# A change to a kernel

A Trainium2 kernel in raw Bass. Each change is traced through the code before it is run; then its result is given, and at the end why.

## The inputs

From the reference program:

~~~python
kernel_name = 'mk_seq_postln_d1_jaxref_r8_22b81a'
_drawn_inputs = setup_inputs
def setup_inputs(seed: int=0):
    np.random.seed(seed)
    _w = jnp.asarray
    def _L0_attn_setup():
        import jax, jax.numpy as jnp
        import numpy as np
        DIM = 512
        N_HEADS = 32
        N_KV_HEADS = 8
        HEAD_DIM = DIM // N_HEADS
        N_REP = N_HEADS // N_KV_HEADS
        ROPE_BASE = 500000.0
        B, S = (2, 256)
        def _rope_cos_sin(seq_len, head_dim):
            inv_freq = 1.0 / ROPE_BASE ** (jnp.arange(0, head_dim, 2, dtype=jnp.float32) / head_dim)
            t = jnp.arange(seq_len, dtype=jnp.float32)
            freqs = jnp.outer(t, inv_freq)
            return (jnp.cos(freqs), jnp.sin(freqs))
        def _apply_rope(x, cos, sin):
            half = x.shape[-1] // 2
            x1, x2 = (x[..., :half], x[..., half:])
            return jnp.concatenate([x1 * cos - x2 * sin, x2 * cos + x1 * sin], axis=-1)
        key = jax.random.key(seed)
        k1, k2, k3 = jax.random.split(key, 3)
        x = jax.random.normal(k1, (B, S, DIM), dtype=jnp.float32)
        qkv_out = (N_HEADS + 2 * N_KV_HEADS) * HEAD_DIM
        w_qkv = jax.random.normal(k2, (qkv_out, DIM), dtype=jnp.float32) * DIM ** (-0.5)
        w_o = jax.random.normal(k3, (DIM, DIM), dtype=jnp.float32) * DIM ** (-0.5)
        return {'x': x, 'w_qkv': w_qkv, 'w_o': w_o}
    _L0_attn_in = _L0_attn_setup()
    def _L0_ffn_setup():
        import jax, jax.numpy as jnp
        import numpy as np
        B, S, D, O, E, R = (4, 256, 512, 512, 8, 16)
        SCALING = 32.0 / 16.0
        MAX_THRESHOLD = 0.125
        key = jax.random.key(seed)
        ks = jax.random.split(key, 8)
        return {'x': jax.random.normal(ks[0], (B, S, D), jnp.float32), 'W_base': jax.random.normal(ks[1], (O, D), jnp.float32) * (1.0 / np.sqrt(D)), 'b_base': jax.random.normal(ks[2], (O,), jnp.float32) * 0.02, 'W_gate': jax.random.normal(ks[3], (E, D), jnp.float32) * (1.0 / np.sqrt(D)), 'W_thr': jax.random.normal(ks[4], (D,), jnp.float32) * (1.0 / np.sqrt(D)), 'b_thr': jax.random.normal(ks[5], (1,), jnp.float32) * 0.02, 'A_w': jax.random.normal(ks[6], (E, R, D), jnp.float32) * (1.0 / np.sqrt(D)), 'B_w': jax.random.normal(ks[7], (E, O, R), jnp.float32) * (1.0 / np.sqrt(R))}
    _L0_ffn_in = _L0_ffn_setup()
    _d = {'L0_attn_x': _L0_attn_in['x'], 'L0_attn_w_qkv': _L0_attn_in['w_qkv'], 'L0_attn_w_o': _L0_attn_in['w_o'], 'L0_ffn_W_base': _L0_ffn_in['W_base'], 'L0_ffn_b_base': _L0_ffn_in['b_base'], 'L0_ffn_W_gate': _L0_ffn_in['W_gate'], 'L0_ffn_W_thr': _L0_ffn_in['W_thr'], 'L0_ffn_b_thr': _L0_ffn_in['b_thr'], 'L0_ffn_A_w': _L0_ffn_in['A_w'], 'L0_ffn_B_w': _L0_ffn_in['B_w']}
    _x0 = _d['L0_attn_x']
    _d['L0_attn_x'] = jax.random.normal(jax.random.fold_in(jax.random.key(seed), 1), (4, 256, 512), dtype=_x0.dtype)
    del _x0
    return _d
def setup_inputs(seed=0):
    import zlib
    import numpy as np
    out = dict(_drawn_inputs(seed))
    spreads = {}
    factors = {'L0_ffn_b_base': 5.53}
    for name, (base, spread) in spreads.items():
        noise = np.random.default_rng([zlib.crc32(name.encode()), seed]).standard_normal(out[name].shape)
        drawn = base * np.exp(spread * noise) if base else spread * noise
        out[name] = jnp.asarray(drawn.astype(out[name].dtype))
    for name, factor in factors.items():
        out[name] = (out[name] * factor).astype(out[name].dtype)
    return out
~~~

## The kernel

This version passes the check below. Parts that the changes do not touch are left out, as marked.

~~~python
from contextlib import ExitStack
import math
import concourse.bass as bass
from concourse import mybir
F32 = mybir.dt.float32
F32R = mybir.dt.float32r
BF16 = mybir.dt.bfloat16
F16 = mybir.dt.float16
ALU = mybir.AluOpType
ACT = mybir.ActivationFunctionType
AX = mybir.AxisListType
P = 128
B, S, D = 4, 256, 512
NT = S // P
KC = D // P
G, R, DH = 8, 4, 16
H = G * R
QK = (R + 1) * P
QKV = QK + G * DH
E, LR = 8, 16
AG = E * LR + E + 2
EPS = 1e-5
SCALING = 2.0
MAX_THRESHOLD = 0.125
SCALE = 1.0 / math.sqrt(DH)
Q_PARTS = (0, 1, 0, 1, 2, 0)
K_PARTS = (0, 0, 1, 1, 0, 2)
ROWS = 16 * len(Q_PARTS)
PAIRS = G // 2
QUAD = 2 * DH
UNITS = B * G
PCOLS = R * S + R * P
MASKED = -1e37
WARM_UP = 56
WAIT_WARM = 44
PROBS = 3
GROUP = 2
GROUPS = G // GROUP
V_RING = 3
LAG_ST, LAG_PV = 4, 5
STEPS = UNITS + LAG_PV
PLAN = {
    0: "q12.2 |", 1: "q12.3 |", 2: "q20.0 | q20.1", 3: "q20.2 q20.3 | q21.0", 4: "q21.1 | q21.2 q21.3", 5: "q22.0 | q22.1",
    6: "q22.2 | q22.3", 7: "| q30.0", 8: "q30.1 | q30.2", 9: "q30.3 | q31.0", 10: "q31.1 | q31.2", 11: "q31.3 w00.0 | w00.1",
    12: "w00.2 | w01.0", 13: "w01.1 |", 14: "w00.3 | w01.2", 15: "w01.3 | q32.0 q32.1", 16: "| q32.2 q32.3", 17: "y00 |",
    18: "y01 a00.0 | a00.1", 19: "a00.2 a00.3 | w10.0", 20: "w10.1 | w10.2", 21: "w11.0 w11.1 | w11.2",
    22: "h00 w10.3 |", 23: "h01 w11.3 | f00.0 f00.1", 24: "f00.2 f00.3 | f01.0", 25: "y10 f01.1 f01.2 | f01.3",
    26: "y11 a10.0 | a10.1", 27: "a10.2 a10.3 | w20.0", 28: "w20.1 | w20.2", 29: "w21.0 w21.1 | w21.2",
    30: "h10 w20.3 |", 31: "h11 w21.3 | f10.0 f10.1", 32: "f10.2 f10.3 f11.0 |", 33: "y20 f11.1 f11.2 f11.3 |",
    34: "y21 a20.0 a20.1 |", 35: "a20.2 a20.3 w30.0 w30.1 |", 36: "w30.2 w31.0 w31.1 w31.2 |",
    37: "w30.3 w31.3 f20.0 f20.1 f20.2 h20 f21.0 y30 f20.3 h21 a30.0 a30.1 y31 f21.1 a30.2 a30.3 f21.2 f21.3 "
        "f30.0 f30.1 f30.2 f30.3 f31.0 f31.1 f31.2 f31.3 h30 h31 |",
}
HEAD = (("qkv", 1, 0), ("qkv", 1, 1))
EVACUATED = {0: HEAD[1:]}
SPLIT_STEP = {(1, 0): 0, (1, 1): 1, (1, 2): 2, (2, 0): 6, (2, 1): 7, (2, 2): 8, (3, 0): 14, (3, 1): 15, (3, 2): 18}
FILL_STEP = {1: 3, 2: 11, 3: 20}
CHUNK_STEP = (2, 3, 4, 5, 6, 7, 8, 9, 10, 12)
X_HIGH_STEP, X_LOW_STEP = 4, 5
KINDS = {"q": "qkv", "w": "wo", "y": "yT", "a": "adapt", "f": "ffn", "h": "hT"}
X_TOK_STEP = (11, 17, 25, 33)
def build(nc, xT, x, wqkv, wo, wb, ag, bw, bbase, bthr, tab, out):
    ctx = ExitStack()
    with ctx:
        def sb(name, shape, dt):
            return ctx.enter_context(nc.sbuf_tensor(name, shape, dt))
        def sem(name):
            return ctx.enter_context(nc.semaphore(name))
        raw = sb("raw", [P, 3 * QKV], F32)
        s_buf, y_buf = (raw[:, i * NT * D:(i + 1) * NT * D].rearrange("p (t d) -> p t d", t=NT) for i in range(2))
        h_w = raw[:, 2 * NT * D:2 * NT * D + NT * E * LR].rearrange("p (t n) -> p t n", t=NT)
        wq = sb("wq", [P, 2, KC, QKV], F32R)
        wq_hi, wq_lo = wq[:, 0, :, :], wq[:, 1, :, :]
        spare_hi = wq_hi[:, :, :].rearrange("p k n -> p (k n)")
        wo_hi, wo_lo = (sb(n, [P, KC, D], F32R) for n in ("wo_hi", "wo_lo"))
# ... lines 76 to 125 left out
        score = [ctx.enter_context(nc.psum_tensor(f"score{i}", [P, 512], F32)) for i in range(2)]
        st = [ctx.enter_context(nc.psum_tensor(f"st{i}", [P, 512], F32)) for i in range(2)]
        o_ps = ctx.enter_context(nc.psum_tensor("o_ps", [P, 512], F32))
        accs = [ctx.enter_context(nc.psum_tensor(f"acc{i}", [P, 512], F32)) for i in range(2)]
        turn_ps = ctx.enter_context(nc.psum_tensor("turn", [P, 512], F32))
# ... lines 131 to 154 left out
        def s_of(b):
            return late_s if b % 2 else s_buf
        def y_of(b):
            return late_y if b % 2 else y_buf
        def yT_of(b):
            return late_yT if b % 2 else (yT_hi, yT_lo)
        def hT_of(b):
            return late_hT if b % 2 else (hT_hi, hT_lo)
        LN, EVAC = ("wo", "ffn"), ("qkv", "wo", "ffn")
        ACC, TURN = ("qkv", "wo", "adapt", "ffn"), ("max", "yT", "hT")
        def pieces(j, late):
            found = []
            for word in PLAN.get(j, "|").split("|")[late].split():
                name, _, q = word.partition(".")
                found.append(((KINDS[name[0]], int(name[1]), int(name[2])), int(q) if q else None))
            return found
        def turns(j, late):
            now = [task for task, q in pieces(j, late) if q is None]
            if not late and j % GROUP == 0 and 0 < j <= UNITS:
                now.insert(0, ("max", (j - 1) // G, (j // GROUP - 1) % GROUPS))
            return now
        def dense_of(j):
            return [task for late in (False, True) for task, q in pieces(j, late) if q == 3]
        def evacuated(j):
            return [*EVACUATED.get(j, ()), *dense_of(j - 1)]
# ... lines 180 to 182 left out
        def nth(task, kinds):
            return sum(t[0] in kinds for t in order[:order.index(task)])
        def starts(j, late):
            found = pieces(j, late)
            return [("value", t[1], 2) if (t[0], t[2], q) == ("qkv", 2, 2) else t for t, q in found
                    if q == 0 or (t[0], t[2], q) == ("qkv", 2, 2)]
# ... lines 189 to 199 left out
        def bank(task):
            return banks[task]
        def last_user(task):
            users = [t for t in begun if banks[t] is banks[task]]
            i = users.index(task)
            return users[i - 1] if i else None
# ... lines 206 to 214 left out
        def held(n):
            if n < first_chunks:
                place = (raw[:, 0:2 * S], raw[:, 2 * S:4 * S], raw[:, 4 * S:8 * S], x_tok[:, :, :].rearrange("p t d -> p (t d)"))[n]
                return place.rearrange("p (k n) -> p k n", n=S)
            return raw[:, slot(n) * QKV:slot(n) * QKV + chunks[n][1]]
        def slot(n):
            return (n - first_chunks) % 3
        def landed(n):
            return first_in[n] if n < first_chunks else raw_in[slot(n)]
        def arrived(n):
            return 16 if n < first_chunks else 16 * ((n - first_chunks) // 3 + 1)
        def turned_pair(n):
            if n == 0 or n > 2:
                return swapped[:, :], roped_cos[:, :]
            return prob[:, n - 1, 0:2 * S], prob[:, n - 1, 2 * S:4 * S]
        chunk_step = {n: CHUNK_STEP[n - first_chunks] for n in range(first_chunks, len(chunks))}
        def copies(b):
            return 2 * len(Q_PARTS) * (b // 2 + 1) + (Q_PARTS.count(0) if b % 2 == 0 else 0)
        block = ctx.enter_context(nc.Block())
        @block.sync
        def _(sp):
            def load_chunk(n):
                if n >= first_chunks:
                    sp.wait_ge(raw_lo, max(n - 2, first_chunks))
                sp.dma_start(held(n), chunks[n][0]).then_inc(landed(n), 16)
            def load_xT(b):
                if b:
                    sp.wait_ge(xT_lo_done, b)
                sp.dma_start(xT_raw[:, :, :], xT[b]).then_inc(xT_in, 16)
# ... lines 244 to 256 left out
            def fill_first(tasks, kinds):
                heads = slice(2 * tasks[0], 2 * tasks[-1] + 2)
                for n in kinds:
                    sp.wait_ge(part_done[n], 3 if n == 2 else tasks[-1] + 1)
                    for s in range(len(Q_PARTS)):
                        if Q_PARTS[s] == n:
                            q = q_aug[0][s:ROWS:len(Q_PARTS), :, :].rearrange("p (g r) t -> p g r t", r=R)
                            sp.dma_start(q[:, :, heads, :], part[n][:, heads, :]).then_inc(aug_in[0], 16)
            def fill_max(b, k):
                n = GROUPS * b + k
                sp.wait_ge(turn_free, nth(("max", b, k), TURN) + 1)
                for c in range(2):
                    sp.dma_start(q_aug[b % 2][ROWS + c:ROWS + c + 1, GROUP * R * k:GROUP * R * (k + 1), :],
                                 m_part[c][:, :]).then_inc(max_in[n % 2], 16)
            load_xT(0)
            for n in range(first_chunks):
                load_chunk(n)
            sp.dma_start(tables[:, :, :], tab).then_inc(tab_in, 16)
            load_xT(1)
            sp.dma_start(b_row[:, :], bbase).then_inc(small_in, 16)
            sp.dma_start(b_thr[:, :], bthr).then_inc(small_in, 16)
            fill_first((0,), (0,))
            load_xT(2)
            fill_first((1,), (0,))
            sp.wait_ge(part_done[0], 3)
            for s in range(2):
                sp.dma_start(k_aug[0][s:ROWS:len(K_PARTS), :, :], part[0][:, R, :]).then_inc(aug_in[0], 16)
            fill_first((0, 1), (1,))
            fill_first((0, 1), (2,))
            sp.dma_start(k_aug[0][K_PARTS.index(2):ROWS:len(K_PARTS), :, :], part[2][:, R, :]).then_inc(aug_in[0], 16)
            def store(b, t):
                sp.wait_ge(ln_done, nth(("ffn", b, t), LN) + 1)
                sp.dma_start(out[b][:, t, :], s_of(b)[:, t, :]).then_inc(stored[t], 16)
            for j in range(STEPS):
                for n in chunk_step:
                    if chunk_step[n] == j + 1:
                        load_chunk(n)
                for b in range(B):
                    if j == X_TOK_STEP[b]:
                        if b:
                            sp.wait_ge(acc_free, nth(("wo", b - 1, 1), EVAC) + 1)
                        sp.dma_start(x_tok[:, :, :], x[b]).then_inc(x_in, 16)
                for kind, b, t in turns(j, False):
                    if kind == "max":
                        fill_max(b, t)
                if j == 2:
                    load_xT(3)
                for b in range(1, B):
                    if j == FILL_STEP[b]:
# ... lines 306 to 308 left out
                for kind, b, t in dense_of(j - 2):
                    if kind == "ffn":
                        store(b, t)
            for kind, b, t in dense_of(STEPS - 1) + dense_of(STEPS):
                if kind == "ffn" and (b, t) != (B - 1, 1):
                    store(b, t)
            sp.wait_ge(last_done, 1)
# ... lines 316 to 319 left out
        def _(pe):
            def take(task, kinds, full, free):
                n = nth(task, kinds)
                if n:
                    pe.wait_ge(free, n)
            def three(dst, a_hi, a_lo, b_hi, b_lo, first, last):
                pe.matmul(dst, a_hi, b_hi, start=first, stop=False)
                pe.matmul(dst, a_hi, b_lo, start=False, stop=False)
                return pe.matmul(dst, a_lo, b_hi, start=False, stop=last)
            def bank_free(task):
                owner = last_user(task)
                if owner is None:
                    if task in tail:
                        pe.wait_ge(score_free, 3 * UNITS)
                elif owner[0] == "adapt":
                    pe.wait_ge(h_copied, owner[1] + 1)
                elif owner[0] == "value":
# ... lines 337 to 339 left out
            def dense_quarter(task, q):
# ... lines 341 to 344 left out
                if kind == "qkv":
                    x_hi, x_lo = x_home[b]
                    if q == 0 and t == 0:
                        pe.wait_ge(xT_hi_done, b + 1)
                        pe.wait_ge(xT_lo_done, b + 1)
                    if b == 0 and (q == 0 or (t, q) == (0, 1)):
                        pe.wait_ge(raw_hi, t + 1 + (t > 0 or q > 0))
                        pe.wait_ge(raw_lo, t + 1 + (t > 0 or q > 0))
                    if t < 2:
                        tile, ks, dst = 2 * t + q // 2, (2 * (q % 2), 2 * (q % 2) + 1), acc[:, (q // 2) * S:(q // 2 + 1) * S]
# ... lines 355 to 372 left out
                elif kind == "adapt":
                    tt = q // 2
                    pe.wait_ge(turn_free, nth(("yT", b, tt), TURN) + 1)
                    for k in (2 * (q % 2), 2 * (q % 2) + 1):
                        if b == 0 and q == 0:
# ... lines 378 to 380 left out
                else:
                    if q == 0 and b == 0 and t == 0:
                        pe.wait_ge(raw_lo, first_chunks + (KC if kind == "wo" else 2 * KC + 2))
                    if kind == "wo":
                        if t == 0:
# ... lines 386 to 389 left out
                    else:
                        if q == 0:
                            pe.wait_ge(turn_free, nth(("yT", b, t), TURN) + 1)
                        last = three(acc[:, :], yT_of(b)[0][:, t, q, :], yT_of(b)[1][:, t, q, :], wb_hi[:, q, :], wb_lo[:, q, :],
                                     q == 0, False)
                    if kind == "ffn" and q == KC - 1 and b < B - 1:
                        pe.wait_ge(turn_free, nth(("hT", b, t), TURN) + 1)
                        last = three(acc[:, :], hT_of(b)[0][:, t, :], hT_of(b)[1][:, t, :], bw_hi[:, :], bw_lo[:, :], False, True)
                if q == 3 and not (kind == "ffn" and b == B - 1):
                    last.then_inc(acc_full, 1)
            def adapters(t):
                pe.wait_ge(turn_free, nth(("hT", B - 1, t), TURN) + 1)
                three(bank(("ffn", B - 1, t))[:, :], late_hT[0][:, t, :], late_hT[1][:, t, :], bw_hi[:, :], bw_lo[:, :],
                      False, True).then_inc(acc_full, 1)
            def scores(u, n):
                b, g = divmod(u, G)
                if g == 0 and n == 0:
                    pe.wait_ge(aug_in[b % 2], 16 * copies(b))
                    if b == 0:
                        pe.wait_ge(consts, 3)
                q, k = q_aug[b % 2], k_aug[b % 2]
                t, heads = ((0, (0, 1, 2, 3)), (1, (0, 1)), (1, (2, 3)))[n]
                use = 3 * u + n
                if use >= 2:
                    pe.wait_ge(score_free, use - 1)
                width = (t + 1) * P
                for i, r in enumerate(heads):
                    pe.matmul(score[use % 2][:, i * width:(i + 1) * width],
                              q[0:ROWS, R * g + r, t * P:(t + 1) * P], k[0:ROWS, g, 0:width],
                              start=True, stop=False)
                    last = pe.matmul(score[use % 2][:, (i + 1) * width - P:(i + 1) * width],
                                     ident_b[:, :], mask_b[:, :], start=False, stop=True)
                last.then_inc(score_full, 1)
            def scores_t(u, n):
                b, g = divmod(u, G)
                if g % GROUP == 0 and n == 0:
                    pair = GROUPS * b + g // GROUP
                    pe.wait_ge(max_in[pair % 2], 32 * (pair // 2 + 1))
                if u == 0 and n == 0:
                    pe.wait_ge(ones, 2)
                    pe.wait_ge(acc_free, nth(("qkv", 1, 2), EVAC) + 1)
                if u == 0 and n == 1:
                    pe.wait_ge(v_step, 1)
                use = 3 * u + n
                if use >= 2:
                    pe.wait_ge(exp_done, use - 1)
                q, k = q_aug[b % 2], k_aug[b % 2]
                if n == 2:
                    last = pe.matmul(st[use % 2][:, :], k[:, g, P:S], q[:, R * g:R * g + R, P:S], start=True, stop=True)
                else:
                    last = pe.matmul(st[use % 2][:, :], k[:, g, 0:P], q[:, R * g + 2 * n:R * g + 2 * n + 2, :],
                                     start=True, stop=True)
                last.then_inc(st_full, 1)
            def values(u):
                b, g = divmod(u, G)
                odd = g % 2
                i = u % PROBS
                pe.wait_ge(masked, 2 * u + 2)
                if g == 0:
                    pe.wait_ge(v_step, max(b + 1, 2))
                if u == 0:
                    pe.wait_ge(consts, 5)
                if not odd and u:
                    pe.wait_ge(o_read, u // 2)
                early = prob[:, i, 0:R * S].rearrange("p (r q) -> p r q", r=R)
                late = prob[:, i, R * S:PCOLS].rearrange("p (r q) -> p r q", r=R)
                for kb in range(NT):
                    for r in range(R):
                        last = pe.matmul(o_ps[QUAD * r:QUAD * (r + 1), odd * S + kb * P:(odd + 1) * S],
                                         v_one[:, b % V_RING, kb, g, :], (late if kb else early)[:, r, :],
                                         start=(not odd and kb == 0), stop=True, skip_group_check=True)
                last.then_inc(pv_done, 1)
            def max_turn(b, k):
                take(("max", b, k), TURN, turn_full, turn_free)
                pe.wait_ge(score_free, 3 * GROUP * (GROUPS * b + k + 1))
                pe.transpose(turn_ps[0:NT * GROUP * R, 0:P], neg_max[:, (GROUPS * b + k) % 2, :, :].rearrange("p h t -> p (h t)"),
                             ident[:, :]).then_inc(turn_full, 1)
            def turn_rows(task, src, ready, count):
                take(task, TURN, turn_full, turn_free)
                pe.wait_ge(ready, count)
                for k in range(KC):
                    last = pe.transpose(turn_ps[:, k * P:(k + 1) * P], src[:, k * P:(k + 1) * P], ident[:, :])
                last.then_inc(turn_full, 1)
            def turn(task):
                kind, b, t = task
                if kind == "max":
                    max_turn(b, t)
                if kind == "yT":
                    turn_rows(task, y_of(b)[:, t, :], ln_done, nth(("wo", b, t), LN) + 1)
                if kind == "hT" and (b, t) != (B - 1, 1):
                    take(task, TURN, turn_full, turn_free)
                    pe.wait_ge(hw_done, b + 1)
                    pe.transpose(turn_ps[:, 0:P], h_w[:, t, :], ident[:, :]).then_inc(turn_full, 1)
                if kind == "hT" and (b, t) == (B - 1, 1):
                    pe.transpose(turn_ps[:, P:2 * P], h_w[:, t, :], ident[:, :]).then_inc(turn_full, 1)
            def dense(j, late):
                for task, q in pieces(j, late):
                    if q is None:
                        turn(task)
                    else:
                        dense_quarter(task, q)
            pe.wait_ge(consts, 2)
            for _ in range(WARM_UP):
                pe.matmul(score[0][:, 0:P], ident_b[:, :], ident_b[:, :], start=True, stop=True)
            for i in range(3):
                for q in range(4):
                    dense_quarter(("qkv", 0, i), q)
            for task in HEAD:
                for q in range(4):
                    dense_quarter(task, q)
            for q in range(2):
                dense_quarter(("qkv", 1, 2), q)
            for _ in range(WAIT_WARM):
                pe.matmul(score[1][:, 0:P], ident_b[:, :], ident_b[:, :], start=True, stop=True)
            for j in range(STEPS):
                first, second, third = j < UNITS, 0 <= j - LAG_ST < UNITS, 0 <= j - LAG_PV < UNITS
                if second:
                    scores_t(j - LAG_ST, 0)
                    scores_t(j - LAG_ST, 1)
                if first:
                    scores(j, 0)
                    scores(j, 1)
                if second:
                    scores_t(j - LAG_ST, 2)
                if third:
                    values(j - LAG_PV)
                for task in turns(j, False):
                    if task[0] == "max":
                        turn(task)
                dense(j, False)
                if first:
                    scores(j, 2)
                dense(j, True)
            dense(STEPS, False)
            adapters(0)
            adapters(1)
        @block.scalar
        def _(act):
            def high(n):
                act.wait_ge(landed(n), arrived(n))
                _, _, hi, _, scale = chunks[n]
                act.activation(hi, held(n), ACT.Copy, scale=scale).then_inc(raw_hi, 1)
            def x_high(b):
                act.wait_ge(xT_in, 16 * (b + 1))
                if b == 2:
                    act.wait_ge(acc_full, nth(("qkv", 0, 2), ACC) + 1)
                act.activation(x_home[b][0], xT_raw[:, :, :], ACT.Copy).then_inc(xT_hi_done, 1)
            def value_copy(b):
                acc = bank(("value", b, 2))
                act.wait_ge(acc_full, nth(("qkv", b, 2), ACC) + 1)
                if b >= V_RING:
                    act.wait_ge(pv_done, G * (b - V_RING + 1))
                if b == 0:
                    act.wait_ge(consts, 5)
                act.activation(v_one[:, b % V_RING, :, :, 0:DH],
                               acc[:, :].rearrange("p (t i d) -> p t i d", t=NT, i=2)[:, :, 0, :].rearrange("p t (g d) -> p t g d", d=DH),
                               ACT.Copy).then_inc(v_high, 1)
            def qkv(b, i):
                acc = bank(("qkv", b, i))
                if (b, i) == (0, 2):
                    act.wait_ge(k_full, 1)
                else:
                    act.wait_ge(acc_full, nth(("qkv", b, i), ACC) + 1)
                n = 3 * b + i
                if n > 2:
                    act.wait_ge(rope_done, n)
                w = 2 * S if i < 2 else S
                swapped = turned_pair(n)[0]
                act.activation(swapped[0:64, 0:w], acc[64:128, 0:w], ACT.Copy).then_inc(swap_done, 1)
                act.activation(swapped[64:128, 0:w], acc[0:64, 0:w], ACT.Copy).then_inc(swap_done, 1)
                if i == 2 and b:
                    value_copy(b)
            def exps(u, n):
                i = u % PROBS
                if u >= PROBS and n == 0:
                    act.wait_ge(pv_done, u - PROBS + 1)
                use = 3 * u + n
                act.wait_ge(st_full, use + 1)
                act.activation(prob[:, i, n * 512:(n + 1) * 512], st[use % 2][:, :], ACT.Exp, scale=SCALE).then_inc(exp_done, 1)
            def attn_high(n):
                b, pair = divmod(n, PAIRS)
                act.wait_ge(attn_done, n + 1)
                if n == PAIRS:
                    act.wait_ge(acc_full, nth(("qkv", 1, 2), ACC) + 1)
                if b >= 2 and pair == 0:
                    act.wait_ge(acc_full, nth(("wo", b - 2, NT - 1), ACC) + 1)
                act.activation(aT_hi[:, b % 2, pair, :], attn[:, n % 2, :], ACT.Copy).then_inc(attn_hi, 1)
            def turned(task):
                kind, b, t = task
                act.wait_ge(turn_full, nth(task, TURN) + 1)
                if b == 0:
                    act.wait_ge(acc_full, nth(("qkv", 3, 2), ACC) + 1)
                if b >= 2:
                    act.wait_ge(acc_full, nth(("ffn", b - 2, t), ACC) + 1)
                act.activation(yT_of(b)[0][:, t, :, :].rearrange("p k q -> p (k q)"), turn_ps[:, :], ACT.Copy).then_inc(turn_hi, 1)
            def h_turned(task):
                kind, b, t = task
                act.wait_ge(turn_full, nth(task, TURN) + 1)
                if b >= 2:
                    act.wait_ge(acc_full, nth(("ffn", b - 2, t), ACC) + 1)
                act.activation(hT_of(b)[0][:, t, :], turn_ps[:, 0:P], ACT.Copy).then_inc(turn_hi, 1)
            def adapt(task):
                kind, b, t = task
                act.wait_ge(acc_full, nth(task, ACC) + 1)
                if b:
                    act.wait_ge(hw_done, b)
                act.activation(h_raw[:, :, :], bank(task)[:, :].rearrange("p (t n) -> p t n", t=NT)[:, :, 0:AG],
                               ACT.Copy).then_inc(h_copied, 1)
            def normalize(n, src, dst, t):
                act.wait_ge(rstd_done, n + 1)
                act.activation(dst, src, ACT.Identity, bias=shift[:, t:t + 1],
                               scale=rstd[:, t:t + 1]).then_inc(ln_done, 1)
            def turn(task):
                if task[0] == "yT":
                    turned(task)
                if task[0] == "hT":
                    h_turned(task)
            def gate(b):
                act.wait_ge(gate_dve, b + 1)
                if b == 0:
                    act.wait_ge(consts, 4)
                for t in range(NT):
                    act.activation(gate_e[:, t, :], h_raw[:, t, E * LR:E * LR + E], ACT.Exp, bias=neg_top[:, t:t + 1],
                                   accum_out=gate_c[:, 0, t:t + 1]).then_inc(gate_act, 1)
                act.activation(gate_c[:, 1, :], h_raw[:, :, AG - 2], ACT.Exp, scale=-1.0,
                               bias=b_thr[:, 0:1]).then_inc(gate_act, 1)
            def tiles_of(i):
                return slice(2 * i, min(2 * i + 2, R + 1))
            def split_first(b, i):
                act.wait_ge(rope_done, 3 * b + i + 1)
                if b:
                    act.wait_ge(aug_in[(b - 1) % 2], 16 * copies(b - 1))
                act.activation(part[0][:, tiles_of(i), :], qk[:, tiles_of(i), :], ACT.Copy).then_inc(part_done[0], 1)
            def split_second(b, i):
                act.wait_ge(rest_done, 3 * b + i + 1)
                act.activation(part[1][:, tiles_of(i), :], qk[:, tiles_of(i), :], ACT.Copy).then_inc(part_done[1], 1)
# ... lines 626 to 645 left out
            def layer_norm(task):
                kind, b, t = task
                if kind == "wo":
                    normalize(nth(task, LN), s_of(b)[:, t, :], y_of(b)[:, t, :], t)
                if kind == "ffn":
                    normalize(nth(task, LN), y_of(b)[:, t, :], s_of(b)[:, t, :], t)
            def last_h_turned():
                act.wait_ge(turn_full, nth(("hT", B - 1, 1), TURN) + 1)
                act.activation(late_hT[0][:, :, :].rearrange("p t q -> p (t q)"), turn_ps[:, 0:2 * P], ACT.Copy).then_inc(turn_hi, 2)
            for j in range(STEPS):
# ... lines 656 to 708 left out
        def _(dve):
            links = [0]
            def link(ins):
                links[0] += 1
                ins.then_inc(dve_chain, 1)
                dve.wait_ge(dve_chain, links[0])
            def low(n):
                dve.wait_ge(raw_hi, n + 1)
                _, _, hi, lo, scale = chunks[n]
                dve.scalar_tensor_tensor(lo, held(n), scale, hi.bitcast(F32), ALU.mult,
                                         ALU.subtract).then_inc(raw_lo, 1)
            def x_low(b):
                dve.wait_ge(xT_hi_done, b + 1)
                dve.tensor_tensor(x_home[b][1], xT_raw[:, :, :], x_home[b][0].bitcast(F32),
                                  ALU.subtract).then_inc(xT_lo_done, 1)
            def qkv(b, i):
                n = 3 * b + i
                acc = bank(("qkv", b, i))
                if n == 2:
                    dve.wait_ge(k_full, 1)
                else:
                    dve.wait_ge(acc_full, nth(("qkv", b, i), ACC) + 1)
                if n == 0:
                    dve.wait_ge(tab_in, 16)
                if n > 2:
                    dve.wait_ge(rope_done, n)
                roped_cos = turned_pair(n)[1]
                dve.wait_ge(swap_done, 2 * n + 2)
                tiles = 2 if i < 2 else 1
                cos = tables[:, 0:1, :].broadcast_to([P, tiles, S])
                ins = dve.tensor_tensor(roped_cos[:, 0:tiles * S].rearrange("p (i t) -> p i t", i=tiles),
                                        acc[:, 0:tiles * S].rearrange("p (i t) -> p i t", i=tiles), cos, ALU.mult)
                ins.then_inc(acc_free, 1)
            def value_sum(b):
                acc = bank(("value", b, 2))
                dve.wait_ge(v_high, b + 1)
                parts = acc[:, :].rearrange("p (t i d) -> p t i d", t=NT, i=2)
                v = v_one[:, b % V_RING, :, :, 0:DH]
                dve.tensor_tensor(v, parts[:, :, 1, :].rearrange("p t (g d) -> p t g d", d=DH), v, ALU.add).then_inc(v_step, 1)
# ... lines 748 to 759 left out
            def max_parts(b, k):
                n = GROUPS * b + k
                dve.wait_ge(turn_full, nth(("max", b, k), TURN) + 1)
                if n:
                    dve.wait_ge(max_in[(n - 1) % 2], 32 * ((n - 1) // 2 + 1))
                src = turn_ps[0:NT * GROUP * R, 0:P]
                link(dve.tensor_copy(m_part[0][:, :], src))
                dve.tensor_tensor(m_part[1][:, :], src, m_part[0][:, :], ALU.subtract).then_inc(turn_free, 1)
            def normalize(n):
                dve.wait_ge(pv_done, 2 * n + 2)
                dve.transpose(o_turn[:, :, :, :].rearrange("p o k c -> p (o k c)"), o_ps[:, :]).then_inc(o_read, 1)
                dve.wait_ge(o_read, n + 1)
                link(dve.reciprocal(o_inv[:, :, :], o_turn[:, :, :, DH]))
                o_norm = o_turn[:, 0, :, :]
                link(dve.tensor_tensor(o_norm.rearrange("p k (o d) -> p k o d", o=2), o_turn[:, :, :, 0:DH].rearrange("p o k d -> p k o d"),
                                       o_inv[:, :, :].rearrange("p o k -> p k o").unsqueeze(3).broadcast_to(
                                           [P, S // QUAD, 2, DH]), ALU.mult))
                if n >= 2:
                    dve.wait_ge(attn_lo, n - 1)
                dve.transpose(attn[:, n % 2, :], o_norm.rearrange("p k c -> p (k c)")).then_inc(attn_done, 1)
            def turned(task):
                kind, b, t = task
                dve.wait_ge(turn_hi, nth(task, ("yT", "hT")) + 1)
                if kind == "hT":
                    hi, lo, src = hT_of(b)[0][:, t, :], hT_of(b)[1][:, t, :], turn_ps[:, 0:P]
                else:
                    hi, lo = (x_[:, t, :, :].rearrange("p k q -> p (k q)") for x_ in yT_of(b))
                    src = turn_ps[:, :]
                dve.tensor_tensor(lo, src, hi.bitcast(F32), ALU.subtract).then_inc(turn_free, 1)
# ... lines 789 to 802 left out
            def moments(task):
                kind, b, t = task
                dve.wait_ge(acc_free, nth(task, EVAC) + 1)
                link(dve.bn_stats(stats[:, t, :], (s_of(b) if kind == "wo" else y_of(b))[:, t, :]))
                dve.bn_aggr(mean_var[:, t, :], stats[:, t, :]).then_inc(stat_done, 1)
            def chained(ins):
                links[0] += 1
                ins.then_inc(dve_chain, 1)
            def after_chained():
                dve.wait_ge(dve_chain, links[0])
            wide = [P, NT, E]
            def gate_top(b):
                dve.wait_ge(h_copied, b + 1)
                dve.tensor_reduce(neg_top[:, :], h_raw[:, :, E * LR:E * LR + E], AX.X, ALU.max,
                                  negate=True).then_inc(gate_dve, 1)
            def gate_one(b):
                dve.wait_ge(gate_act, 3 * (b + 1))
                chained(dve.tensor_scalar(gate_c[:, 1, :], gate_c[:, 1, :], 1.0, None, ALU.add))
            def gate_inverse(b):
                after_chained()
                link(dve.reciprocal(gate_r[:, :, :], gate_c[:, :, :]))
                dve.tensor_scalar(gate_t[:, :], gate_r[:, 1, :], MAX_THRESHOLD, None, ALU.mult)
                chained(dve.tensor_tensor(gate_w[:, :, :], gate_e[:, :, :],
                                          gate_r[:, 0, :].unsqueeze(2).broadcast_to(wide), ALU.mult))
            def gate_threshold(b):
                after_chained()
                link(dve.tensor_tensor(gate_w[:, :, :], gate_w[:, :, :],
                                       gate_t[:, :].unsqueeze(2).broadcast_to(wide), ALU.subtract))
                chained(dve.tensor_scalar(gate_w[:, :, :], gate_w[:, :, :], 0.0, None, ALU.max))
            def gate_sum(b):
                after_chained()
                link(dve.tensor_reduce(w_sum[:, :], gate_w[:, :, :], AX.X, ALU.add))
                chained(dve.scalar_tensor_tensor(w_sum[:, :], w_sum[:, :], 0.0, w_sum[:, :], ALU.is_equal, ALU.add))
            def gate_weights(b):
# ... lines 837 to 840 left out
                if b:
                    dve.wait_ge(turn_full, nth(("hT", b - 1, NT - 1), TURN) + 1)
                for t in range(NT):
                    ins = dve.tensor_tensor(h_w[:, t, :].rearrange("p (e r) -> p e r", e=E),
# ... lines 845 to 847 left out
            def turn(task):
                if task[0] == "max":
                    max_parts(task[1], task[2])
                else:
                    turned(task)
            def rotate(n):
                tiles = 1 if n == 2 else 2
                sin = tables[:, 1:2, :].broadcast_to([P, tiles, S])
                swapped = turned_pair(n)[0]
                swap = swapped[:, 0:tiles * S].rearrange("p (i t) -> p i t", i=tiles)
                chained(dve.tensor_tensor(swap, swap, sin, ALU.mult))
            def rotate_add(n):
                i = n % 3
                tiles = 1 if i == 2 else 2
                swapped, roped_cos = turned_pair(n)
                if n == 3:
                    dve.wait_ge(part_done[2], 3)
                after_chained()
                dve.tensor_tensor(qk[:, 2 * i:2 * i + tiles, :].rearrange("p i t -> p (i t)"), roped_cos[:, 0:tiles * S],
                                  swapped[:, 0:tiles * S], ALU.add).then_inc(rope_done, 1)
            def split_first(i):
                c = slice(2 * i, min(2 * i + 2, R + 1))
                dve.wait_ge(part_done[0], i + 1)
                dve.tensor_tensor(qk[:, c, :], qk[:, c, :], part[0][:, c, :], ALU.subtract).then_inc(rest_done, 1)
            def split_second(i):
                c = slice(2 * i, min(2 * i + 2, R + 1))
                dve.wait_ge(part_done[1], i + 1)
                dve.wait_ge(rest_done, i + 1)
                dve.tensor_tensor(part[2][:, c, :], qk[:, c, :], part[1][:, c, :], ALU.subtract).then_inc(part_done[2], 1)
# ... lines 877 to 883 left out
            rotate_add(0)
            x_low(1)
            qkv(0, 1)
            rotate(1)
# ... lines 888 to 899 left out
            def statistics(task):
                residual(task)
                moments(task)
            def last_h_low():
                dve.wait_ge(turn_hi, nth(("hT", B - 1, 1), ("yT", "hT")) + 1)
                hi, lo = (x_[:, :, :].rearrange("p t q -> p (t q)") for x_ in late_hT)
                dve.tensor_tensor(lo, turn_ps[:, 0:2 * P], hi.bitcast(F32), ALU.subtract).then_inc(turn_free, 2)
            def variance(task):
                n, t = nth(task, LN), task[2]
                dve.wait_ge(stat_done, n + 1)
                dve.tensor_scalar(var_eps[:, t:t + 1], mean_var[:, t, 1:2], EPS, 0.0, ALU.add, ALU.add).then_inc(var_done, 1)
            def last_normalize(task):
                kind, b, t = task
                dve.wait_ge(rstd_done, nth(task, LN) + 1)
                for c in (slice(0, S), slice(S, D)):
                    dve.tensor_scalar(s_of(b)[:, t, c], y_of(b)[:, t, c], mean_var[:, t, 0:1], rstd[:, t:t + 1], ALU.subtract,
                                      ALU.mult).then_inc(last_done, 1)
            for j in range(STEPS):
                first = j < UNITS
                gates = [b for kind, b, t in dense_of(j - 1) if kind == "adapt"]
                if first:
                    maximum(j, 0)
                    maximum(j, 1)
                for task in turns(j, False):
                    if task[0] == "max":
                        turn(task)
                if j >= UNITS and (j - LAG_PV) % 2 and j < STEPS - 1:
                    normalize((j - LAG_PV) // 2)
                for b in gates:
                    gate_top(b)
                for task in dense_of(j - 1):
                    if task[0] in LN:
                        statistics(task)
                for task in turns(j, False):
                    if task[0] == "hT":
                        turn(task)
                if first:
                    maximum(j, 2)
                for task in turns(j, False):
                    if task[0] == "yT":
                        turn(task)
                for task in evacuated(j):
                    if task[0] == "qkv":
                        qkv(task[1], task[2])
                    if task[0] == "qkv" and task[2] == 2:
                        value_sum(task[1])
                for b in gates:
                    gate_one(b)
                    gate_inverse(b)
                    gate_threshold(b)
                for n in chunk_step:
                    if chunk_step[n] == j - 1:
                        low(n)
                if j == X_LOW_STEP:
                    x_low(3)
                if 0 <= j - LAG_PV < UNITS and (j - LAG_PV) % 2 and (j < UNITS or j == STEPS - 1):
                    normalize((j - LAG_PV) // 2)
                for kind, b, t in dense_of(j - 2):
                    if kind == "adapt":
                        gate_sum(b)
                        gate_weights(b)
            b = B - 1
            gate_sum(b - 1)
            gate_weights(b - 1)
            statistics(("wo", b, 0))
            turn(("hT", b - 1, 0))
            statistics(("wo", b, 1))
            turn(("yT", b, 0))
            turn(("hT", b - 1, 1))
            turn(("yT", b, 1))
            statistics(("ffn", b - 1, 0))
            gate_top(b)
            gate_one(b)
# ... lines 973 to 975 left out
            gate_weights(b)
            statistics(("ffn", b - 1, 1))
            last_h_low()
            statistics(("ffn", b, 0))
            statistics(("ffn", b, 1))
            variance(("ffn", b, 1))
            last_normalize(("ffn", b, 1))
        @block.gpsimd
        def _(pool):
            links = [0]
            def link(ins):
                links[0] += 1
                ins.then_inc(pool_chain, 1)
                pool.wait_ge(pool_chain, links[0])
# ... lines 990 to 1001 left out
            def qkv(b, i):
                n = 3 * b + i
                tiles = 2 if i < 2 else 1
                w = tiles * S
                pool.wait_ge(swap_done, 2 * n + 2)
                sin = tables[:, 1:2, :].broadcast_to([P, tiles, S])
                swap = swapped[:, 0:w].rearrange("p (i t) -> p i t", i=tiles)
                link(pool.tensor_tensor(swap, swap, sin, ALU.mult))
                pool.wait_ge(acc_free, nth(("qkv", b, i), EVAC) + 1)
                if i == 0:
                    pool.wait_ge(part_done[2], 3 * b)
                pool.tensor_tensor(qk[:, 2 * i:2 * i + tiles, :].rearrange("p i t -> p (i t)"), roped_cos[:, 0:w],
                                   swapped[:, 0:w], ALU.add).then_inc(rope_done, 1)
            def split_first(b, i):
                c = slice(2 * i, min(2 * i + 2, R + 1))
                pool.wait_ge(part_done[0], 3 * b + i + 1)
                pool.tensor_tensor(qk[:, c, :], qk[:, c, :], part[0][:, c, :],
                                   ALU.subtract).then_inc(rest_done, 1)
            def x_low(b):
                pool.wait_ge(xT_hi_done, b + 1)
                pool.tensor_tensor(x_home[b][1], xT_raw[:, :, :], x_home[b][0].bitcast(F32),
                                   ALU.subtract).then_inc(xT_lo_done, 1)
            def split_second(b, i):
                c = slice(2 * i, min(2 * i + 2, R + 1))
                pool.wait_ge(part_done[1], 3 * b + i + 1)
                pool.wait_ge(rest_done, 3 * b + i + 1)
                pool.tensor_tensor(part[2][:, c, :], qk[:, c, :], part[1][:, c, :], ALU.subtract).then_inc(part_done[2], 1)
            def mask(u):
                i = u % PROBS
                for c, width in ((0, S), (R * S, P)):
                    pool.wait_ge(exp_done, 3 * u + (3 if c else 2))
                    v = prob[:, i, c:c + R * width].rearrange("p (r q) -> p r q", r=R)[:, :, 0:P]
                    pool.affine_select(out=v, in_=v, compare_op=ALU.is_ge, fill=0.0, base=0,
                                       pattern=[[0, R], [1, P]], channel_multiplier=-1).then_inc(masked, 1)
            def attn_low(n):
                b, pair = divmod(n, PAIRS)
                pool.wait_ge(attn_hi, n + 1)
                pool.tensor_tensor(aT_lo[:, b % 2, pair, :], attn[:, n % 2, :], aT_hi[:, b % 2, pair, :].bitcast(F32),
                                   ALU.subtract).then_inc(attn_lo, 1)
            def inverse_deviation(n, t):
                pool.wait_ge(stat_done, n + 1)
                link(pool.tensor_scalar(var_eps[:, t:t + 1], mean_var[:, t, 1:2], EPS, 0.0, ALU.add, ALU.add))
                link(pool.tensor_tensor(rstd[:, t:t + 1], var_eps[:, t:t + 1], half[:, t:t + 1], ALU.pow))
                pool.tensor_scalar(shift[:, t:t + 1], mean_var[:, t, 0:1], rstd[:, t:t + 1], -1.0, ALU.mult,
                                   ALU.mult).then_inc(rstd_done, 1)
            def add_bias(b, t):
                pool.wait_ge(ln_done, nth(("wo", b, t), LN) + 1)
                pool.tensor_tensor(s_of(b)[:, t, :], y_of(b)[:, t, :], b_row[:, :], ALU.add).then_inc(yb_done, 1)
            for j in range(STEPS):
                if 0 <= j - LAG_ST < UNITS:
                    mask(j - LAG_ST)
                if j < STEPS - 1 and 0 <= j - LAG_PV - 1 and (j - LAG_PV - 1) % 2:
                    attn_low((j - LAG_PV - 1) // 2)
                for kind, b, t in dense_of(j - 3):
                    if kind == "wo":
                        add_bias(b, t)
                for kind, b, t in evacuated(j):
                    if kind == "qkv":
                        qkv(b, t)
                if j == 1:
                    x_low(2)
                for b in range(1, B):
                    for i in range(3):
                        if SPLIT_STEP[b, i] == j - 1:
                            split_second(b, i)
                for b in range(1, B):
                    for i in range(3):
                        if SPLIT_STEP[b, i] == j:
                            split_first(b, i)
                for task in dense_of(j - 1):
                    if task[0] in LN:
                        inverse_deviation(nth(task, LN), task[2])
                if j == STEPS - 1:
                    attn_low((j - LAG_PV) // 2)
            b = B - 1
            for t in range(NT):
                inverse_deviation(nth(("wo", b, t), LN), t)
            add_bias(b, 0)
            inverse_deviation(nth(("ffn", b - 1, 0), LN), 0)
            add_bias(b, 1)
            inverse_deviation(nth(("ffn", b - 1, 1), LN), 1)
            inverse_deviation(nth(("ffn", b, 0), LN), 0)
            pool.wait_ge(var_done, 1)
            pool.tensor_tensor(rstd[:, 1:2], var_eps[:, 1:2], half[:, 1:2], ALU.pow).then_inc(rstd_done, 1)
def kernel(L0_attn_x, L0_attn_w_qkv, L0_attn_w_o, L0_ffn_W_base, L0_ffn_b_base, L0_ffn_W_gate, L0_ffn_W_thr,
# ... lines 1087 to 1096 left out
    def chunked(w):
        return np.ascontiguousarray(w.T.reshape(KC, P, w.shape[0]).transpose(1, 0, 2))
# ... lines 1099 to 1109 left out
    arrays = {
        "xT": np.ascontiguousarray(x.reshape(B, S, KC, P).transpose(0, 3, 2, 1)),
        "x": np.ascontiguousarray(x),
        "wqkv": chunked(np.asarray(L0_attn_w_qkv)[cols]),
        "wo": chunked(np.asarray(L0_attn_w_o)[:, rows]),
        "wb": chunked(np.asarray(L0_ffn_W_base)),
        "ag": chunked(adapter).reshape(P, KC * AG),
# ... lines 1117 to 1122 left out
    aps = {n: nc.dram_tensor(f"in_{n}", a.shape, mybir.dt.from_np(a.dtype), kind="ExternalInput").ap()
           for n, a in arrays.items()}
    out = nc.dram_tensor("out", (B, S, D), F32, kind="ExternalOutput").ap()
# ... lines 1126 to 1131 left out
~~~

## The check

Each version is built for the chip and then run in the instruction-level simulator with its race detector on. The run must end, and the outputs must be finite and agree with the reference within bounds. A version can fail by a data race, a semaphore race, a deadlock, NaN or inf, wrong values, a read of memory that it has not written, or a refusal by the build. The simulator fills memory that was never written with NaN and refuses most reads of bytes that still belong to an earlier tile. The race detector takes semaphore waits and drains, with what follows from them, as order. Queue order serves between TensorE's matmuls and transposes, except in the row-tile case below; on another engine it does not order a compute instruction's write after an earlier compute instruction's read, whatever the distance. It also counts as data races, when nothing orders them, two engines on one PSUM bank and 32-partition quadrant, reads included; two matmuls from different row tiles of one tiling mode into one bank and quadrant; and two Pool instructions in which different Q7 cores both read or both write the same 16 partitions, the cores being counted from each operand's start partition. A wait on an engine's compute instruction covers its earlier compute instructions. Most reads of SBUF or PSUM bytes last written under another tensor's name are refused, padding included.

## Change 1, to the kernel above

~~~diff
--- before.py
+++ after.py
@@ -32,7 +32,7 @@
 PCOLS = R * S + R * P
 MASKED = -1e37
 WARM_UP = 56
-WAIT_WARM = 44
+WAIT_WARM = 50
 PROBS = 3
 GROUP = 2
 GROUPS = G // GROUP
@@ -41,15 +41,15 @@
 STEPS = UNITS + LAG_PV
 PLAN = {
     0: "q12.2 |", 1: "q12.3 |", 2: "q20.0 | q20.1", 3: "q20.2 q20.3 | q21.0", 4: "q21.1 | q21.2 q21.3", 5: "q22.0 | q22.1",
-    6: "q22.2 | q22.3", 7: "| q30.0", 8: "q30.1 | q30.2", 9: "q30.3 | q31.0", 10: "q31.1 | q31.2", 11: "q31.3 w00.0 | w00.1",
-    12: "w00.2 | w01.0", 13: "w01.1 |", 14: "w00.3 | w01.2", 15: "w01.3 | q32.0 q32.1", 16: "| q32.2 q32.3", 17: "y00 |",
-    18: "y01 a00.0 | a00.1", 19: "a00.2 a00.3 | w10.0", 20: "w10.1 | w10.2", 21: "w11.0 w11.1 | w11.2",
-    22: "h00 w10.3 |", 23: "h01 w11.3 | f00.0 f00.1", 24: "f00.2 f00.3 | f01.0", 25: "y10 f01.1 f01.2 | f01.3",
-    26: "y11 a10.0 | a10.1", 27: "a10.2 a10.3 | w20.0", 28: "w20.1 | w20.2", 29: "w21.0 w21.1 | w21.2",
-    30: "h10 w20.3 |", 31: "h11 w21.3 | f10.0 f10.1", 32: "f10.2 f10.3 f11.0 |", 33: "y20 f11.1 f11.2 f11.3 |",
+    6: "q22.2 | q22.3", 7: "|", 8: "q30.0 | q30.1", 9: "q30.2 q30.3 | q31.0", 10: "q31.1 | q31.2", 11: "q31.3 w00.0 | w00.1",
+    12: "w00.2 |", 13: "w01.0 | w01.1", 14: "w00.3 | w01.2", 15: "w01.3 | q32.0 q32.1", 16: "| q32.2", 17: "q32.3 y00 |",
+    18: "a00.0 y01 | a00.1", 19: "a00.2 a00.3 | w10.0", 20: "w10.1 | w10.2", 21: "w11.0 w11.1 | w11.2",
+    22: "w10.3 h00 |", 23: "w11.3 h01 | f00.0 f00.1", 24: "f00.2 f00.3 | f01.0", 25: "y10 f01.1 f01.2 | f01.3",
+    26: "a10.0 y11 | a10.1", 27: "a10.2 a10.3 | w20.0", 28: "w20.1 | w20.2", 29: "w21.0 w21.1 | w21.2",
+    30: "w20.3 h10 |", 31: "w21.3 h11 | f10.0 f10.1", 32: "f10.2 f10.3 |", 33: "y20 f11.0 f11.1 f11.2 f11.3 |",
     34: "y21 a20.0 a20.1 |", 35: "a20.2 a20.3 w30.0 w30.1 |", 36: "w30.2 w31.0 w31.1 w31.2 |",
-    37: "w30.3 w31.3 f20.0 f20.1 f20.2 h20 f21.0 y30 f20.3 h21 a30.0 a30.1 y31 f21.1 a30.2 a30.3 f21.2 f21.3 "
-        "f30.0 f30.1 f30.2 f30.3 f31.0 f31.1 f31.2 f31.3 h30 h31 |",
+    37: "f20.0 w30.3 w31.3 f20.1 f20.2 h20 f21.0 y30 f20.3 h21 a30.0 a30.1 y31 f21.1 a30.2 a30.3 f21.2 f21.3 "
+        "f30.0 f30.1 f30.2 f30.3 f31.0 f31.1 h30 h31 f31.2 m30 f31.3 m31 |",
 }
 HEAD = (("qkv", 1, 0), ("qkv", 1, 1))
 EVACUATED = {0: HEAD[1:]}
@@ -57,7 +57,7 @@
 FILL_STEP = {1: 3, 2: 11, 3: 20}
 CHUNK_STEP = (2, 3, 4, 5, 6, 7, 8, 9, 10, 12)
 X_HIGH_STEP, X_LOW_STEP = 4, 5
-KINDS = {"q": "qkv", "w": "wo", "y": "yT", "a": "adapt", "f": "ffn", "h": "hT"}
+KINDS = {"q": "qkv", "w": "wo", "y": "yT", "a": "adapt", "f": "ffn", "h": "hT", "m": "moe"}
 X_TOK_STEP = (11, 17, 25, 33)
 def build(nc, xT, x, wqkv, wo, wb, ag, bw, bbase, bthr, tab, out):
     ctx = ExitStack()
@@ -276,7 +276,6 @@
             sp.dma_start(b_row[:, :], bbase).then_inc(small_in, 16)
             sp.dma_start(b_thr[:, :], bthr).then_inc(small_in, 16)
             fill_first((0,), (0,))
-            load_xT(2)
             fill_first((1,), (0,))
             sp.wait_ge(part_done[0], 3)
             for s in range(2):
@@ -284,6 +283,7 @@
             fill_first((0, 1), (1,))
             fill_first((0, 1), (2,))
             sp.dma_start(k_aug[0][K_PARTS.index(2):ROWS:len(K_PARTS), :, :], part[2][:, R, :]).then_inc(aug_in[0], 16)
+            load_xT(2)
             def store(b, t):
                 sp.wait_ge(ln_done, nth(("ffn", b, t), LN) + 1)
                 sp.dma_start(out[b][:, t, :], s_of(b)[:, t, :]).then_inc(stored[t], 16)
@@ -476,6 +476,8 @@
                     max_turn(b, t)
                 if kind == "yT":
                     turn_rows(task, y_of(b)[:, t, :], ln_done, nth(("wo", b, t), LN) + 1)
+                if kind == "moe":
+                    adapters(t)
                 if kind == "hT" and (b, t) != (B - 1, 1):
                     take(task, TURN, turn_full, turn_free)
                     pe.wait_ge(hw_done, b + 1)
@@ -509,10 +511,12 @@
                 if first:
                     scores(j, 0)
                     scores(j, 1)
-                if second:
+                if second and first:
                     scores_t(j - LAG_ST, 2)
                 if third:
                     values(j - LAG_PV)
+                if second and not first:
+                    scores_t(j - LAG_ST, 2)
                 for task in turns(j, False):
                     if task[0] == "max":
                         turn(task)
@@ -521,8 +525,6 @@
                     scores(j, 2)
                 dense(j, True)
             dense(STEPS, False)
-            adapters(0)
-            adapters(1)
         @block.scalar
         def _(act):
             def high(n):
@@ -943,6 +945,8 @@
                         qkv(task[1], task[2])
                     if task[0] == "qkv" and task[2] == 2:
                         value_sum(task[1])
+                if j == STEPS - 1:
+                    normalize((j - LAG_PV) // 2)
                 for b in gates:
                     gate_one(b)
                     gate_inverse(b)
@@ -952,7 +956,7 @@
                         low(n)
                 if j == X_LOW_STEP:
                     x_low(3)
-                if 0 <= j - LAG_PV < UNITS and (j - LAG_PV) % 2 and (j < UNITS or j == STEPS - 1):
+                if 0 <= j - LAG_PV < UNITS and (j - LAG_PV) % 2 and j < UNITS:
                     normalize((j - LAG_PV) // 2)
                 for kind, b, t in dense_of(j - 2):
                     if kind == "adapt":
@@ -1055,11 +1059,11 @@
                 for kind, b, t in dense_of(j - 3):
                     if kind == "wo":
                         add_bias(b, t)
+                if j == 1:
+                    x_low(2)
                 for kind, b, t in evacuated(j):
                     if kind == "qkv":
                         qkv(b, t)
-                if j == 1:
-                    x_low(2)
                 for b in range(1, B):
                     for i in range(3):
                         if SPLIT_STEP[b, i] == j - 1:
~~~

### Trace

1. Hunks in order.
- `WAIT_WARM` 44 to 50: more warm-up matmuls into `score[1]`.
- `PLAN`: moves q30, w01, q32.3, a00.0, h10/h11, f11.0 and f20.0, and adds m30/m31 at step 37. This touches `accs`, `turn_ps`, `acc_full`, `acc_free`, `turn_full` and `turn_free`.
- `KINDS`: adds "m".
- SP: `load_xT(2)` moves behind the batch-0 fills (`xT_raw`, `xT_in`).
- PE: `turn` handles "moe"; the trailing `adapters` calls are removed; `scores_t(.,2)` moves after `values` when j >= 32.
- DVE: `normalize(15)` at j=36 moves before `gate_one`.
- Pool: `x_low(2)` moves ahead of the evacuation loop.

2. WAIT_WARM. The six extra matmuls write `score[1][:, 0:P]` with `start=True`, ahead of every score, on the same in-order PE queue. `scores(0,1)` overwrites that bank later, also with `start=True`. Harmless.

3. Pool `x_low(2)`. At j=1, `evacuated(1)` is `EVACUATED.get(1, ())` plus `dense_of(0)`. Step 0 holds only q12.2, so the list is empty and the emitted order is unchanged.

4. SP `load_xT(2)`. It now follows waits for `part_done[0]` and `part_done[2]` to reach 3 and for `part_done[1]` to reach 2. Could ACT's `x_high(2)`, which waits for `xT_in` 48, stand before a batch-0 split? That call site is left out, so this stays undecided and is not guessed at. Pool's consumer sits at j=1.

5. PE order of `values` and `scores_t(.,2)` at j=32: `scores_t(28,0)`, `scores_t(28,1)`, `values(27)`, `scores_t(28,2)`. `values(27)` waits for `masked` 56, from `mask(27)` at Pool's j=31, which needs exps of unit 27 only. 27 is odd, so there is no `o_read` wait. At j=33 `values(28)` waits for `o_read` 14, from `normalize(13)` at DVE's j=32. Neither needs `scores_t(u,2)` of the same step. The `st_full` order is unchanged. Closed.

6. DVE `normalize(15)` at j=36. It waits for `pv_done` 32, i.e. `values(31)`, which PE issues at j=36 needing `mask(31)`. `gate_top(2)` is still earlier on DVE, so ACT's `gate(2)` is not held. `link` and `chained` share one count, and `gate_inverse` still follows `gate_one`. No trouble shows.

7. Step 37. m30 and m31 wait for `turn_free` through h30/h31. `last_h_turned` and `last_h_low` add 2, and those come after DVE work on batch 2 and `gate_weights(3)`, none of which needs f31. h31 still directly follows h30. `acc_full` goes up at m30, then m31, matching ffn(3,0), ffn(3,1). f20.0 now precedes w30.3; whether its bank is free depends on the left-out bank assignment. The `tail` branch, `pe.wait_ge(score_free, 3 * UNITS)`, suggests a score bank only for a `tail` task whose bank has no earlier owner.

8. Steps 7 to 13. q30.0 moves to step 8 early. The preceding q22 and its value finish at step 6 late, so DVE evacuates them at j=7, before step 8. q30.3 stays at 9 and q31.3 at 11. w01.0 at 13 still ends with w01.3 at 15. Ordinary.

9. Steps 16 to 18. q32.2 is at 16 late, q32.3 at 17 early, then y00. ACT's `turned` for b=0 waits for `acc_full` of ("qkv",3,2); q32.3 stands before y00 on PE, so that wait is met. `split_first(3,2)` on Pool is at j=18, after the evacuation loop of the same step, as (1,2) is at j=2.

10. What of the banks? `dense_of(17)` now holds ("qkv",3,2), so `evacuated(18)` holds it. Previously q32.3 was at 16 and the evacuation was at 17. At step 18 PE's early list is "a00.0 y01", so a00 begins there. Which PSUM bank can it take?
- Eight banks exist: `score` 2, `st` 2, `o_ps`, `accs` 2, `turn_ps`. At j=18 the scores, transposed scores, values and turns use six of them, leaving `accs` for dense work.
- `starts` gives ("value",3,2) a bank of its own at q32.2. The value region is `acc[:, :]` split as (t i d) with t=2, i=2, 512 columns: a full bank. The K part takes `S`=256 columns and is read as `acc[:, 0:S]`. Together they are 768 columns, so the two occupy both `accs`.
- They are the last two begun before a00. Hence a00's bank was last used by qkv(3,2) or value(3,2).

11. When is either released? DVE's `qkv(3,2)` reads the K bank and increments `acc_free`; `value_sum(3)` reads the value bank and increments `v_step`. Both sit in `for task in evacuated(j)` at j=18. DVE's order at j=18 is `maximum(18,0)`, `maximum(18,1)`, max turns, statistics, hT turns, `if first: maximum(j, 2)`, yT turns, and only then `evacuated`. 18 < 32, so `first` holds.

12. PE's order at j=18: `scores_t(14,0)`, `scores_t(14,1)`, `scores(18,0)`, `scores(18,1)`, `scores_t(14,2)`, `values(13)`, the max turn, `dense(18, False)` = a00.0, y01, then `scores(18,2)`. `maximum(18,2)` consumes scores(18,2); its body is left out, yet `score_free` must count that read and the score exists only after PE writes it.
- The cycle: a00.0 waits in `bank_free` for the release of qkv(3,2) or value(3,2). That release is behind `maximum(18,2)` on DVE's queue. `maximum(18,2)` waits for `score_full` of scores(18,2). scores(18,2) is behind a00.0 on PE's queue.

13. Could the old plan have had the same shape? There q32.3 was late at 16, DVE evacuated at 17, and a00.0 came at 18: one full step between. q12.3 at 1 followed by q20.0 at step 2 early looks alike, but `scores_t` at u=0 waits for `acc_free` of ("qkv",1,2) and for `v_step`, so q12 and its value sit in `st`, while q20 takes a bank of the head tasks. The new a00.0 has no such escape.

14. `bank_free` is partly left out. The printed branches show it waits by owner kind ("adapt", "value", others). If it omitted the wait, a00.0 would overwrite unread K or V instead; the printed structure points to the wait.

15. Other moves: a10.0 before y11 at 26 takes the bank of f00 (done at 24, evacuated at j=25). h10 after w20.3 and h00 after w10.3 only swap issue order. f11.0 at 33 follows y20, and w21 (done at 31) is evacuated at j=32.

16. Weighing: the cycle at step 18 follows from queue order on PE and DVE on every schedule and comes before the step-37 question. The `load_xT(2)` placement is a possible earlier stall of the same class. The forecast is that the run stops with PE, DVE and then the others waiting on each other.

Verdict before the run: it deadlocks (chance of passing: 7 in 100).

### Result

The version deadlocked.

~~~text
DeadlockException: Deadlock detected!
simulate(): machine quiescent with 8 timeline(s) still parked — deadlock:
  Core 0: DVE waits for PE, PE waits for DVE.
  Core 0: DVE is stuck at I-3151 (TensorReduce, kernel.py:759): score_full (Sem135) is 56 and must be >= 57. PE I-1340 (Matmult, kernel.py:420) would add 1, but comes 15 instructions after I-1322, where PE is stuck; 39 more instructions would add to it.
  Core 0: PE is stuck at I-1322 (EventSemaphore, just before kernel.py:326): acc_free (Sem118) is 13 and must be >= 14. DVE I-3157 (TensorTensor, kernel.py:741) would add 1, but comes 3 instructions after I-3151, where DVE is stuck; 14 more instructions would add to it.
  Core 0: SP is stuck at I-166 (DMACopy, kernel.py:269): turn_free (Sem121) is 10 and must be >= 12. DVE I-3153 (TensorTensor, kernel.py:790) would add 1, but comes 1 instruction after I-3151, where DVE is stuck; 20 more instructions would add to it.
  Core 0: ACT is stuck at I-2561 (EventSemaphore, just before kernel.py:586): turn_full (Sem120) is 10 and must be >= 11. PE I-1335 (Matmult, kernel.py:471) would add 1, but comes 11 instructions after I-1322, where PE is stuck; 21 more instructions would add to it.
  Core 0: PL is stuck at I-3800 (TensorTensor, kernel.py:1013): swap_done (Sem122) is 22 and must be >= 24. ACT I-2565 (Activation, kernel.py:560) would add 1, but comes 3 instructions after I-2561, where ACT is stuck; 1 more instruction would add to it.
~~~

## Trying a fix

Steps 10 to 12 found it: PE's acc_free 13 of 14 is qkv(3,2)'s evacuation; DVE's score_full 56 of 57 is maximum(18,2). The line placing q32.3 at 17 is the fault. A repair can restore evacuation at 17; moving y01 alone leaves that cycle.

~~~diff
--- before.py
+++ after.py
@@ -43,5 +43,5 @@
     0: "q12.2 |", 1: "q12.3 |", 2: "q20.0 | q20.1", 3: "q20.2 q20.3 | q21.0", 4: "q21.1 | q21.2 q21.3", 5: "q22.0 | q22.1",
     6: "q22.2 | q22.3", 7: "|", 8: "q30.0 | q30.1", 9: "q30.2 q30.3 | q31.0", 10: "q31.1 | q31.2", 11: "q31.3 w00.0 | w00.1",
-    12: "w00.2 |", 13: "w01.0 | w01.1", 14: "w00.3 | w01.2", 15: "w01.3 | q32.0 q32.1", 16: "| q32.2", 17: "q32.3 y00 |",
+    12: "w00.2 |", 13: "w01.0 | w01.1", 14: "w00.3 | w01.2", 15: "w01.3 | q32.0 q32.1", 16: "| q32.2 q32.3", 17: "y00 |",
     18: "a00.0 y01 | a00.1", 19: "a00.2 a00.3 | w10.0", 20: "w10.1 | w10.2", 21: "w11.0 w11.1 | w11.2",
     22: "w10.3 h00 |", 23: "w11.3 h01 | f00.0 f00.1", 24: "f00.2 f00.3 | f01.0", 25: "y10 f01.1 f01.2 | f01.3",
~~~

With q32.3 late at 16, DVE evacuates at 17 and acc_free reaches 14 without scores(18,2) or y01. The task order and nth counts stay the same. Steps 19 to 36 keep a full step between a release and an early start if the two accs alternate. The risk is step 37, where f20.0 precedes w30.3 and its bank rests on left-out lines; the tail branch makes a score bank likely. Chance of passing: 84 in 100.

The patched version passed the check.

The run confirms that the cycle is gone and that `f20.0` ahead of `w30.3` ends correctly; no chip ran it. The patch cures the fault. It gives up the move of `q32.3` to step 17 and keeps `a00.0` ahead of `y01`. The forecast's "Steps 19 to 36 keep a full step" is false under its alternation: `a20.3` is at 35, and `w31.0` early at 36. The `accs` alternation and the score bank were guesses at left-out lines.

## Why change 1 failed

The rule comes from queue order and waits: PE may wait for a bank's release only where nothing that the releasing engine awaits up to that release, directly or through another engine, stands later on PE's queue. Before the change a full step lay between: `q32.3` late at 16, DVE's evacuation at 17, `a00.0` at 18. A chip would hang too: the Trainium skill's page "Debugging Trainium Hangs" lists unsatisfiable semaphore waits as a cause (not run).

The trace in hindsight. The forecast was right, and by the real cause. Steps 10 to 12 decided it. One side remark is false: step 13 takes the `v_step` wait in `scores_t` as a sign that q12's value sits in `st`. That wait is `pe.wait_ge(v_step, 1)`, and batch 0's `value_sum` meets it, since the step loop calls `value_sum` only for batches 1 to 3. The verdict does not rest on it. Steps 10, 13 and 14 rested on the left-out bank assignment and `bank_free`; the message confirms that the wait exists and, through 14, that the owner is qkv(3,2). The rest of step 13's account of q12 and q20 is not shown by the message. Step 4's doubt about `load_xT(2)` is settled: the engines reached step 18, and the patched version keeps that move. Step 7's doubt about f20.0 before w30.3, with m30 and m31, was not reached in the failing run; the patched version keeps those lines and passed.

To carry over. When a plan edit moves a task's last quarter a step later, find where its bank is evacuated, and check that PE's next use of that bank does not stand ahead of any PE work, a score or a turn alike, that the evacuating engine awaits before that evacuation, directly or through another engine.
